# A change to a kernel

A Trainium2 kernel in Tile for eight cores. Each change is traced through the code before it is run; then its result is given, and at the end why.

## The reference

~~~python
import numpy as np
import jax
import jax.numpy as jnp
def _softmax(x, axis=-1):
    return jax.nn.softmax(x, axis=axis)
def _gelu(x):
    return jax.nn.gelu(x, approximate=True)
def _silu(x):
    return jax.nn.silu(x)
def _sigmoid(x):
    return jax.nn.sigmoid(x)
def _layernorm(x, axis=-1, eps=1e-05):
    m = jnp.mean(x, axis=axis, keepdims=True)
    v = jnp.var(x, axis=axis, keepdims=True)
    return (x - m) / jnp.sqrt(v + eps)
def _scatter_add(tgt, idx, src, axis=0):
    return tgt.at[idx].add(src)
def _segment_sum(src, seg, n):
    return jax.ops.segment_sum(src, seg, n)
kernel_name = 'mk_macaron_d1_jaxref_r8_2745a8'
def setup_float32(seed: int=0):
    np.random.seed(seed)
    _w = jnp.asarray
    def _L0_attn_setup():
        import jax, jax.numpy as jnp
        import numpy as np
        import math
        HIDDEN = 256
        NUM_HEADS = 16
        HEAD_SIZE = HIDDEN // NUM_HEADS
        BATCH = 2
        SEQ = 256
        key = jax.random.key(0)
        k_x, k_wq, k_bq, k_wo, k_bo = jax.random.split(key, 5)
        scale_in = 1.0 / math.sqrt(HIDDEN)
        return {'x': jax.random.normal(k_x, (BATCH, SEQ, HIDDEN), dtype=jnp.float32), 'Wqkv': jax.random.normal(k_wq, (HIDDEN, 3 * HIDDEN), dtype=jnp.float32) * scale_in, 'bqkv': jax.random.normal(k_bq, (3 * HIDDEN,), dtype=jnp.float32) * 0.01, 'Wo': jax.random.normal(k_wo, (HIDDEN, HIDDEN), dtype=jnp.float32) * scale_in, 'bo': jax.random.normal(k_bo, (HIDDEN,), dtype=jnp.float32) * 0.01}
    _L0_attn_in = _L0_attn_setup()
    def _L0_ffn_setup():
        import jax, jax.numpy as jnp
        import numpy as np
        HIDDEN = 256
        N_EXPERTS = 8
        N_SHARED = 2
        TOP_K = 2
        MOE_FF = 176
        SHARED_FF = N_SHARED * MOE_FF
        SCALE = 2.5
        BATCH, SEQ = (2, 128)
        key = jax.random.key(0)
        ks = jax.random.split(key, 8)
        s = 0.02
        return {'hidden_states': jax.random.normal(ks[0], (BATCH, SEQ, HIDDEN), jnp.float32), 'gate_w': jax.random.normal(ks[1], (N_EXPERTS, HIDDEN), jnp.float32) * s, 'shared_wg': jax.random.normal(ks[2], (SHARED_FF, HIDDEN), jnp.float32) * s, 'shared_wu': jax.random.normal(ks[3], (SHARED_FF, HIDDEN), jnp.float32) * s, 'shared_wd': jax.random.normal(ks[4], (HIDDEN, SHARED_FF), jnp.float32) * s, 'exp_wg': jax.random.normal(ks[5], (N_EXPERTS, MOE_FF, HIDDEN), jnp.float32) * s, 'exp_wu': jax.random.normal(ks[6], (N_EXPERTS, MOE_FF, HIDDEN), jnp.float32) * s, 'exp_wd': jax.random.normal(ks[7], (N_EXPERTS, HIDDEN, MOE_FF), jnp.float32) * s}
    _L0_ffn_in = _L0_ffn_setup()
    _d = {'L0_attn_x': _L0_attn_in['x'], 'L0_attn_Wqkv': _L0_attn_in['Wqkv'], 'L0_attn_bqkv': _L0_attn_in['bqkv'], 'L0_attn_Wo': _L0_attn_in['Wo'], 'L0_attn_bo': _L0_attn_in['bo'], 'L0_ffn_gate_w': _L0_ffn_in['gate_w'], 'L0_ffn_shared_wg': _L0_ffn_in['shared_wg'], 'L0_ffn_shared_wu': _L0_ffn_in['shared_wu'], 'L0_ffn_shared_wd': _L0_ffn_in['shared_wd'], 'L0_ffn_exp_wg': _L0_ffn_in['exp_wg'], 'L0_ffn_exp_wu': _L0_ffn_in['exp_wu'], 'L0_ffn_exp_wd': _L0_ffn_in['exp_wd']}
    _x0 = _d['L0_attn_x']
    _d['L0_attn_x'] = jax.random.normal(jax.random.fold_in(jax.random.key(0), 1), (4, 512, 256), dtype=_x0.dtype)
    del _x0
    return _d
def reference_float32(L0_attn_x, L0_attn_Wqkv, L0_attn_bqkv, L0_attn_Wo, L0_attn_bo, L0_ffn_gate_w, L0_ffn_shared_wg, L0_ffn_shared_wu, L0_ffn_shared_wd, L0_ffn_exp_wg, L0_ffn_exp_wu, L0_ffn_exp_wd):
    def _L0_attn_ref(x, Wqkv, bqkv, Wo, bo):
        import jax, jax.numpy as jnp
        import numpy as np
        import math
        HIDDEN = 256
        NUM_HEADS = 16
        HEAD_SIZE = HIDDEN // NUM_HEADS
        BATCH = 2
        SEQ = 256
        b, s, _ = x.shape
        kqv = x @ Wqkv + bqkv
        kqv = kqv.reshape(b, s, 3, NUM_HEADS, HEAD_SIZE)
        q = kqv[:, :, 0]
        k = kqv[:, :, 1]
        v = kqv[:, :, 2]
        scores = jnp.einsum('bsnh,btnh->bnst', k, q) / math.sqrt(HEAD_SIZE)
        ones = jnp.ones_like(scores)
        scores = jnp.triu(scores) + -10000.0 * jnp.tril(ones, k=-1)
        attn = jax.nn.softmax(scores, axis=2)
        out = jnp.einsum('bnkq,bknh->bqnh', attn, v)
        out = out.reshape(b, s, NUM_HEADS * HEAD_SIZE)
        return out @ Wo + bo
    def _L0_ffn_ref(hidden_states, gate_w, shared_wg, shared_wu, shared_wd, exp_wg, exp_wu, exp_wd):
        import jax, jax.numpy as jnp
        import numpy as np
        HIDDEN = 256
        N_EXPERTS = 8
        N_SHARED = 2
        TOP_K = 2
        MOE_FF = 176
        SHARED_FF = N_SHARED * MOE_FF
        SCALE = 2.5
        BATCH, SEQ = (2, 128)
        B, S, D = hidden_states.shape
        T = B * S
        xf = hidden_states.reshape(T, D)
        scores = jax.nn.sigmoid(xf @ gate_w.T)
        topk_w, topk_idx = jax.lax.top_k(scores, TOP_K)
        topk_w = topk_w / (topk_w.sum(axis=-1, keepdims=True) + 1e-20)
        topk_w = topk_w * SCALE
        shared_out = jax.nn.silu(xf @ shared_wg.T) * (xf @ shared_wu.T) @ shared_wd.T
        h = jax.nn.silu(jnp.einsum('td,efd->etf', xf, exp_wg)) * jnp.einsum('td,efd->etf', xf, exp_wu)
        all_out = jnp.einsum('etf,edf->etd', h, exp_wd)
        picked = all_out[topk_idx, jnp.arange(T)[:, None]]
        routed_out = (topk_w[..., None] * picked).sum(axis=1)
        return (shared_out + routed_out).reshape(B, S, D)
    x = L0_attn_x
    x = x + 0.5 * _L0_ffn_ref(_layernorm(x, axis=-1), L0_ffn_gate_w, L0_ffn_shared_wg, L0_ffn_shared_wu, L0_ffn_shared_wd, L0_ffn_exp_wg, L0_ffn_exp_wu, L0_ffn_exp_wd)
    x = x + _L0_attn_ref(_layernorm(x, axis=-1), L0_attn_Wqkv, L0_attn_bqkv, L0_attn_Wo, L0_attn_bo)
    x = x + 0.5 * _L0_ffn_ref(_layernorm(x, axis=-1), L0_ffn_gate_w, L0_ffn_shared_wg, L0_ffn_shared_wu, L0_ffn_shared_wd, L0_ffn_exp_wg, L0_ffn_exp_wu, L0_ffn_exp_wd)
    return x
_drawn_inputs = setup_float32
def setup_float32(seed=0):
    import zlib
    import numpy as np
    out = dict(_drawn_inputs(seed))
    spreads = {}
    factors = {'L0_attn_bqkv': 4.878,
     'L0_attn_bo': 5.872,
     'L0_ffn_gate_w': 8.569,
     'L0_ffn_shared_wg': 2.893,
     'L0_ffn_shared_wu': 2.862,
     'L0_ffn_shared_wd': 2.857,
     'L0_ffn_exp_wg': 2.721,
     'L0_ffn_exp_wu': 2.692,
     'L0_ffn_exp_wd': 2.679}
    for name, (base, spread) in spreads.items():
        noise = np.random.default_rng([zlib.crc32(name.encode()), seed]).standard_normal(out[name].shape)
        drawn = base * np.exp(spread * noise) if base else spread * noise
        out[name] = jnp.asarray(drawn.astype(out[name].dtype))
    for name, factor in factors.items():
        out[name] = (out[name] * factor).astype(out[name].dtype)
    return out
def setup_inputs():
    return {k: jnp.asarray(v).astype(jnp.bfloat16) for k, v in setup_float32(0).items()}
def reference(**inputs):
    out = reference_float32(**{k: v.astype(jnp.float32) for k, v in inputs.items()})
    return jax.tree.map(lambda v: v.astype(jnp.bfloat16), out)
~~~

## The kernel

This version passes the check below.

~~~python
import contextlib
import numpy as np
import ml_dtypes
import concourse.bass as bass
import concourse.tile as tile
from concourse import mybir
from concourse.kernels.custom_comms.operand import DstId, remote_transfer
from concourse.libnrt import (
    PhysicalAddress,
    get_dma_mask_from_physical,
    logical_to_physical_core_id,
)
from concourse.masks import make_identity
F32 = mybir.dt.float32
BF = mybir.dt.bfloat16
ALU = mybir.AluOpType
ACT = mybir.ActivationFunctionType
AX = mybir.AxisListType
PSUM = bass.MemoryType.PSUM
LNEXP = "natural_log_exp_and_others"
NODE = 128
FF = 1408
FFT = 1760
NCH = 14
def input_shard_spec():
    return {"L0_attn_x": (("core_a", "core_b"), None, None)}
def _target(arm, rank):
    lg = arm.logical - arm.logical % 8 + rank
    ph = logical_to_physical_core_id(lg, arm.node_id_4, trn_type="TRN2")
    src = arm.pa.phys
    return PhysicalAddress.from_phys(ph), get_dma_mask_from_physical(src, ph)
def kernel(tc: tile.TileContext, ins: dict, outs: list) -> None:
    nc = tc.nc
    v, s, g, t, sy = nc.vector, nc.scalar, nc.gpsimd, nc.tensor, nc.sync
    out = outs[0]
    x_in = ins["L0_attn_x"]
    jreg = sy.partition_id() % 2
    u = np.arange(64)
    m = np.zeros((2, 128, 64), np.float32)
    for j in range(2):
        m[j, 0:64] = u[:, None] <= u[None, :]
        m[j, 64:128] = (u[:, None] <= u[None, :]) if j == 1 else (u[:, None] < u[None, :])
    mask_d = nc.inline_tensor(m.astype(ml_dtypes.bfloat16), name="maskc")
    with (
        tc.tile_pool(name="const", bufs=1) as cp,
        tc.tile_pool(name="big", bufs=1) as bp,
        tc.tile_pool(name="work", bufs=3) as wk,
        tc.tile_pool(name="ps", bufs=1, space=PSUM) as ps,
    ):
        def p_tile(dt=F32):
            return ps.tile([128, 512 if dt == F32 else 1024], dt, name="ps", tag="P", bufs=8)
        def run(*gens):
            gens = list(gens)
            while gens:
                gens = [q for q in gens if next(q, gens) is not gens]
        st_ = contextlib.ExitStack()
        E = mybir.EngineType
        st_.enter_context(tc.manual_schedule(engines={E.Activation, E.PE, E.DVE, E.Pool}))
        s.preload_act_table(ACT.Silu)
        idf = cp.tile([128, 128], F32, name="idf")
        make_identity(nc, idf[:])
        idb = cp.tile([128, 128], BF, name="idb")
        v.tensor_copy(out=idb[:], in_=idf[:])
        ones = cp.tile([128, 128], BF, name="ones")
        v.memset(ones[:], 1.0)
        mhalf = cp.tile([128, 1], F32, name="mhalf")
        v.memset(mhalf[:], -0.5)
        tops = []
        for i in range(4):
            top = cp.tile([128, 8], F32, name=f"top{i}")
            v.memset(top[:], -1.0)
            tops.append(top)
        x0 = bp.tile([128, 2, 256], BF, name="x0")
        sy.dma_start(
            out=x0[:],
            in_=x_in[0].rearrange("(k p j) d -> j p k d", k=2, p=128)[bass.ds(jreg, 1)],
        )
        gw = cp.tile([8, 256], BF, name="gw")
        s.dma_start(out=gw[:], in_=ins["L0_ffn_gate_w"][:, :])
        wS, wE = {}, {}
        for nm in ("wg", "wu"):
            wS[nm] = bp.tile([128, 2, 384], BF, name=nm + "S")
            wE[nm] = bp.tile([128, 2, FF], BF, name=nm + "E")
            v.memset(wS[nm][:, :, 352:], 0.0)
        for nm in ("wg", "wu"):
            sy.dma_start_transpose(out=wS[nm][:, :, 0:352], in_=ins["L0_ffn_shared_" + nm][:, :])
        for nm in ("wg", "wu"):
            sy.dma_start_transpose(
                out=wE[nm][:], in_=ins["L0_ffn_exp_" + nm].rearrange("e f d -> (e f) d")
            )
        wdn = bp.tile([128, 8, 2, 176], BF, name="wdn")
        sy.dma_start(out=wdn[:], in_=ins["L0_ffn_exp_wd"].rearrange("e (p r) f -> p e (r f)", r=2))
        sdn = bp.tile([128, 2, 352], BF, name="sdn")
        sy.dma_start(out=sdn[:], in_=ins["L0_ffn_shared_wd"].rearrange("(p r) f -> p r f", r=2))
        wqkv = bp.tile([128, 2, 768], BF, name="wqkv")
        sy.dma_start(out=wqkv[:], in_=ins["L0_attn_Wqkv"].rearrange("(k p) f -> p k f", p=128))
        wo = bp.tile([128, 2, 256], BF, name="wo")
        sy.dma_start(out=wo[:], in_=ins["L0_attn_Wo"].rearrange("(k p) f -> p k f", p=128))
        brow = cp.tile([1, 768], BF, name="brow")
        sy.dma_start(out=brow[:], in_=ins["L0_attn_bqkv"].rearrange("(o f) -> o f", o=1))
        bo = cp.tile([1, 256], BF, name="bo")
        sy.dma_start(out=bo[:], in_=ins["L0_attn_bo"].rearrange("(o f) -> o f", o=1))
        mask = cp.tile([128, 64], BF, name="mask")
        sy.dma_start(out=mask[:], in_=mask_d[bass.ds(jreg, 1)].rearrange("o p f -> (o p) f"))
        wop = bp.tile([128, 4, 256], BF, name="wop")
        g.memset(wop[:].bitcast(F32), 0.0)
        qw = bp.tile([128, 2, 2, 16, 32], BF, name="qw")
        g.memset(qw[:].bitcast(F32), 0.0)
        Vp = bp.tile([128, 4, 16, 32], BF, name="Vp")
        v.memset(Vp[:].bitcast(F32), 0.0)
        bpad = cp.tile([1, 2, 16, 32], BF, name="bpad")
        v.memset(bpad[:].bitcast(F32), 0.0)
        wdT = bp.tile([128, NCH, 256], BF, name="wdT")
        v.memset(wdT[96:128, 2, :].bitcast(F32), 0.0)
        for j in range(4):
            sy.dma_start(
                out=wop[32 * j : 32 * j + 16, :, :],
                in_=ins["L0_attn_Wo"].rearrange("(c j i) d -> j i c d", j=4, i=16)[j],
            )
        gwT = cp.tile([128, 2, 8], F32, name="gwT")
        p = p_tile(BF)
        for k in range(2):
            t.transpose(p[:, k * 8 : k * 8 + 8], gw[:, k * 128 : (k + 1) * 128], idb[0:8, 0:8])
        v.tensor_copy(out=gwT[:], in_=p[:, 0:16].rearrange("p (k e) -> p k e", k=2))
        def norm(x, xn):
            st = wk.tile([128, 6], F32, name="st")
            mv = wk.tile([128, 2], F32, name="mv")
            rs = wk.tile([128, 1], F32, name="rs")
            v.bn_stats(out=st[:], in_=x)
            v.bn_aggr(out=mv[:], in_=st[:])
            v.tensor_scalar(out=rs[:], in0=mv[:, 1:2], scalar1=1e-5, scalar2=None, op0=ALU.add)
            g.tensor_tensor(out=rs[:], in0=rs[:], in1=mhalf[:], op=ALU.pow)
            yield
            v.tensor_scalar(out=xn, in0=x, scalar1=mv[:, 0:1], scalar2=rs[:], op0=ALU.subtract, op1=ALU.mult)
        def ln_logits(x, xT, out):
            xn = wk.tile([128, 256], F32, name="xn")
            yield from norm(x, xn[:])
            p = p_tile()
            for k in range(2):
                t.transpose(p[:, k * 128 : (k + 1) * 128], xn[:, k * 128 : (k + 1) * 128], idf[:])
            yield
            pv = p[:, 0:256].rearrange("p (k f) -> p k f", k=2)
            x32 = wk.tile([128, 2, 128], F32, name="x32")
            v.tensor_copy(out=xT, in_=pv)
            s.copy(out=x32[:], in_=pv)
            yield
            p = p_tile()
            for k in range(2):
                t.matmul(p[:, 0:8], lhsT=x32[:, k, :], rhs=gwT[:, k, :], start=(k == 0), stop=(k == 1))
            sl = wk.tile([128, 8], F32, name="sl")
            s.activation(out=sl[:], in_=p[:, 0:8], func=ACT.Silu)
            out.extend((p[:, 0:8], sl))
        def each(n, shape, dt, nm):
            return [wk.tile(shape, dt, name=f"{nm}{i}") for i in range(n)]
        def route(lg):
            n = len(lg)
            r = range(n)
            sc, m8, rest = (each(n, [128, 8], F32, nm) for nm in ("sc", "m8", "rest"))
            den, w, w16 = each(n, [128, 1], F32, "den"), each(n, [128, 8], F32, "w"), each(n, [128, 8, 16], BF, "w16")
            tp = [tops.pop() for _ in r]
            for i in r:
                v.tensor_scalar(out=sc[i][:], in0=lg[i][0], scalar1=1e-30, scalar2=None, op0=ALU.add)
            for i in r:
                v.reciprocal(out=sc[i][:], in_=sc[i][:])
            for i in r:
                v.tensor_tensor(out=sc[i][:], in0=sc[i][:], in1=lg[i][1][:], op=ALU.mult)
            for i in r:
                v.max(out=m8[i][:], in_=sc[i][:])
            for i in r:
                v.tensor_copy(out=tp[i][:, 0:2], in_=m8[i][:, 0:2])
                v.tensor_scalar(
                    out=den[i][:], in0=m8[i][:, 0:1], scalar1=m8[i][:, 1:2], scalar2=1e-20, op0=ALU.add, op1=ALU.add
                )
            for i in r:
                v.match_replace(out=rest[i][:], in_to_replace=tp[i][:], in_values=sc[i][:], imm_value=0.0)
                v.reciprocal(out=den[i][:], in_=den[i][:])
            for i in r:
                v.tensor_tensor(out=w[i][:], in0=sc[i][:], in1=rest[i][:], op=ALU.subtract)
            for i in r:
                v.tensor_scalar(
                    out=w16[i][:],
                    in0=w[i][:].unsqueeze(2).broadcast_to((128, 8, 16)),
                    scalar1=den[i][:],
                    scalar2=1.25,
                    op0=ALU.mult,
                    op1=ALU.mult,
                )
            return w16
        def spread(w16, wb):
            p = p_tile(BF)
            n = len(w16)
            for i in range(n):
                t.transpose(p[:, i * 128 : (i + 1) * 128], w16[i][:].rearrange("p e i -> p (e i)"), idb[:])
            v.tensor_copy(out=wb, in_=p[:, 0 : n * 128])
        def prep_d():
            wdr = bp.tile([128, 2, FF], BF, name="wdr")
            for r in range(2):
                v.tensor_copy(out=wdr[:, r, :].rearrange("p (e f) -> p e f", e=8), in_=wdn[:, :, r, :])
            yield
            for c0 in (3, 7, 11, 0):
                cs = range(c0, {0: 3, 3: 7, 7: 11, 11: 14}[c0])
                p = p_tile(BF)
                for c in cs:
                    for r in range(2):
                        o = ((c - c0) * 2 + r) * 128
                        if c < 3:
                            n = min(128, 352 - c * 128)
                            src = sdn[:, r, c * 128 : c * 128 + n]
                        else:
                            n = 128
                            src = wdr[:, r, c - 3 : FF : 11]
                        t.transpose(p[0:n, o : o + 128], src, idb[:])
                for c in ([0, 1], [2]) if c0 == 0 else (list(cs),):
                    n = 96 if c == [2] else 128
                    src = p[0:n, (c[0] - c0) * 256 : (c[-1] + 1 - c0) * 256].rearrange(
                        "p (c r d) -> p c r d", r=2, d=128
                    )
                    dst = wdT[0:n, c[0] : c[-1] + 1, :].rearrange("p c (d r) -> p c r d", r=2)
                    if c0 == 0:
                        v.tensor_scalar(out=dst, in0=src, scalar1=0.5, scalar2=None, op0=ALU.mult)
                    else:
                        s.copy(out=dst, in_=src)
                yield
        ORDER = (*range(3, NCH), 0, 1, 2)
        def w_chunk(nm, c, k):
            if c < 3:
                return wS[nm][:, k, c * 128 : (c + 1) * 128]
            return wE[nm][:, k, c - 3 : FF : 11]
        def mm_chunks(wn, cs, xT, n):
            P = p_tile()
            for i, c in enumerate(cs):
                for k in range(2):
                    t.matmul(
                        P[:, i * n : (i + 1) * n], lhsT=w_chunk(wn, c, k), rhs=xT[:, k, :], start=(k == 0), stop=(k == 1)
                    )
            return P
        def weigh(sg, cs, wb, n, eng=v):
            i0 = sum(c < 3 for c in cs)
            if i0 < len(cs):
                eng.tensor_tensor(
                    out=sg[:, i0 : len(cs), :],
                    in0=sg[:, i0 : len(cs), :],
                    in1=wb.unsqueeze(1).broadcast_to((128, len(cs) - i0, n)),
                    op=ALU.mult,
                )
        def down(hc, x, xo):
            po = p_tile()
            for i, c in enumerate(ORDER):
                t.matmul(po[:, 0:256], lhsT=hc(c), rhs=wdT[:, c, :], start=(i == 0), stop=(i == NCH - 1))
            yield
            v.tensor_tensor(out=xo, in0=po[:, 0:256], in1=x, op=ALU.add)
        def ffn(xT, wb, hs):
            for ti in range(4):
                cs = range(4 * ti, min(4 * ti + 4, NCH))
                n = len(cs)
                P = mm_chunks("wg", cs, xT, 128)
                sg = wk.tile([128, 4, 128], BF, name="sg")
                s.activation(out=sg[:, 0:n, :].rearrange("p i f -> p (i f)"), in_=P[:, 0 : n * 128], func=ACT.Silu)
                P = mm_chunks("wu", cs, xT, 128)
                weigh(sg, cs, wb, 128)
                h = wk.tile([128, 4, 128], BF, name=f"h{ti}", bufs=2)
                v.tensor_tensor(
                    out=h[:, 0:n, :].rearrange("p i f -> p (i f)"),
                    in0=P[:, 0 : n * 128],
                    in1=sg[:, 0:n, :].rearrange("p i f -> p (i f)"),
                    op=ALU.mult,
                )
                hs.append(h)
                yield
        bcol = cp.tile([128, 8], F32, name="bcol")
        bob = cp.tile([128, 256], F32, name="bob")
        bvc = cp.tile([128, 2], BF, name="bvc")
        def prep_q():
            for qk in range(2):
                g.tensor_copy(
                    out=qw[:, :, qk, :, 0:16],
                    in_=wqkv[:, :, qk * 256 : (qk + 1) * 256].rearrange("p k (h n) -> p k h n", h=16),
                )
            g.tensor_copy(
                out=bpad[:, :, :, 0:16], in_=brow[:, 0:512].rearrange("o (q h n) -> o q h n", q=2, h=16)
            )
        def prep_b():
            pb = p_tile()
            bpv = bpad[:].rearrange("o q h n -> o (q h n)")
            for c in range(8):
                t.matmul(
                    pb[:, c : c + 1], lhsT=bpv[:, c * 128 : (c + 1) * 128], rhs=ones[0:1, 0:1], start=True, stop=True
                )
            for c in range(2):
                t.matmul(
                    pb[:, 8 + c : 9 + c],
                    lhsT=brow[:, 512 + c * 128 : 512 + (c + 1) * 128],
                    rhs=ones[0:1, 0:1],
                    start=True,
                    stop=True,
                )
            s.copy(out=bcol[:], in_=pb[:, 0:8])
            s.copy(out=bvc[:], in_=pb[:, 8:10])
        def prep_o():
            pb3 = p_tile()
            for c in range(2):
                t.matmul(
                    pb3[:, 0:256],
                    lhsT=bvc[:, c : c + 1].broadcast_to((128, 128)),
                    rhs=wo[:, c, :],
                    start=(c == 0),
                    stop=False,
                )
            t.matmul(pb3[:, 0:256], lhsT=ones[0:1, :], rhs=bo[:], start=False, stop=True)
            s.copy(out=bob[:], in_=pb3[:, 0:256])
        x1 = [bp.tile([128, 256], F32, name=f"x1{b}") for b in range(2)]
        x2 = [bp.tile([128, 256], F32, name=f"x2{b}") for b in range(2)]
        xT2 = [bp.tile([128, 2, 128], BF, name=f"xTb{b}") for b in range(2)]
        xTp = [bp.tile([128, 2, 128], BF, name=f"xTp{b}") for b in range(2)]
        def norm2(b):
            xn = wk.tile([128, 256], BF, name="xnb")
            yield from norm(x1[b][:], xn[:])
            yield
            p = p_tile(BF)
            for k in range(2):
                t.transpose(p[:, k * 128 : (k + 1) * 128], xn[:, k * 128 : (k + 1) * 128], idb[:])
            v.tensor_copy(out=xT2[b][:], in_=p[:, 0:256].rearrange("p (k f) -> p k f", k=2))
        def send2(b, cc):
            for arm in tc.SwitchCoreId([mybir.EngineType.Pool], n=4 * NODE):
                pa, mk = _target(arm, (arm.logical % 8) ^ 1)
                assert mk == 0xFFFF, mk
                cc.remote_dma(
                    xTp[b][:], xT2[b][:], remote_sem=cc.sems[b], pid=pa.pnc, routing_id=pa.rid, dma_engine_mask=mk
                )
            cc.wait_inc(cc.sems[b], 16, acquire=[xTp[b][:]])
        qT = [bp.tile([128, 4, 128], BF, name=f"qT{b}") for b in range(2)]
        kT = [bp.tile([128, 4, 2, 2, 64], BF, name=f"kT{b}") for b in range(2)]
        oT = [bp.tile([128, 4, 128], BF, name=f"oT{b}") for b in range(2)]
        def proj(b, peer):
            qwv = qw[:].rearrange("p k q h n -> p k q (h n)")
            src = (xTp if peer else xT2)[b]
            for qk in (1,) if peer else (0, 1):
                P = p_tile()
                for c in range(4):
                    for k in range(2):
                        t.matmul(
                            P[:, c * 128 : (c + 1) * 128],
                            lhsT=qwv[:, k, qk, c * 128 : (c + 1) * 128],
                            rhs=src[:, k, :],
                            start=(k == 0),
                            stop=(k == 1),
                        )
                pin = P[:].rearrange("p (c f) -> p c f", c=4)
                bias = bcol[:, 4 * qk : 4 * qk + 4].unsqueeze(2).broadcast_to((128, 4, 128))
                if qk:
                    v.tensor_tensor(
                        out=kT[b][:, :, :, peer, :],
                        in0=pin.rearrange("p c (k f) -> p c k f", k=2),
                        in1=bias.rearrange("p c (k f) -> p c k f", k=2),
                        op=ALU.add,
                    )
                else:
                    v.tensor_tensor(out=qT[b][:], in0=pin, in1=bias, op=ALU.add)
                yield
            P = p_tile()
            o = 64 * peer
            for kb in range(2):
                for k in range(2):
                    t.matmul(
                        P[o : o + 64, kb * 256 : (kb + 1) * 256],
                        lhsT=src[:, k, kb * 64 : (kb + 1) * 64],
                        rhs=wqkv[:, k, 512:768],
                        start=(k == 0),
                        stop=(k == 1),
                    )
            s.copy(
                out=Vp[o : o + 64, 2 * b : 2 * b + 2, :, 0:16],
                in_=P[o : o + 64, :].rearrange("p (k h n) -> p k h n", k=2, h=16),
            )
        mk4 = mask[:].unsqueeze(1).broadcast_to((128, 4, 64))
        mk2 = mask[:].unsqueeze(1).broadcast_to((128, 2, 64))
        def smm(dst, b, c, j, kb):
            sl = slice(32 * j, 32 * j + 32)
            q0 = 64 if kb == 2 * b + 1 else 0
            t.matmul(
                dst,
                lhsT=kT[kb // 2][sl, c, kb % 2].rearrange("p o f -> p (o f)"),
                rhs=qT[b][sl, c, q0:128],
                start=True,
                stop=True,
            )
        def exp_tiles(Ps, nz, w, masked, mk, nm):
            pts = []
            for j in range(4):
                pt = wk.tile([128, 512], BF, name=f"{nm}{j}", bufs=2)
                if nz > 1:
                    s.activation(
                        out=pt[:].rearrange("p (z f) -> p z f", z=nz)[:, :, 0:w],
                        in_=Ps[j][:].rearrange("p (z f) -> p z f", z=nz)[:, :, 0:w],
                        func=ACT.Exp,
                        scale=0.25,
                    )
                else:
                    s.activation(out=pt[:, 0:w], in_=Ps[j][:, 0:w], func=ACT.Exp, scale=0.25)
                dg = pt[:, masked:512].rearrange("p (z f) -> p z f", f=128)[:, :, 0:64]
                v.tensor_tensor(out=dg, in0=dg, in1=mk, op=ALU.mult)
                pts.append(pt)
            return pts
        def att0(c2):
            Ps = [p_tile() for _ in range(4)]
            for z in range(2):
                for kb in range(2):
                    for j in range(4):
                        o = z * 256 + kb * 128
                        smm(Ps[j][:, o : o + 128 - 64 * kb], 0, 2 * c2 + z, j, kb)
            return exp_tiles(Ps, 2, 192, 0, mk4, "pa")
        def pv0(c, pts):
            z = (c % 2) * 256
            pv(0, c, lambda j, kb: pts[j][:, z + kb * 128 : z + kb * 128 + 128 - 64 * kb])
        def att1(c):
            Ps = [p_tile() for _ in range(4)]
            for kb in range(4):
                for j in range(4):
                    smm(Ps[j][:, kb * 128 : kb * 128 + (64 if kb == 3 else 128)], 1, c, j, kb)
            return exp_tiles(Ps, 1, 448, 256, mk2, "pb")
        def pv1(c, pts):
            pv(1, c, lambda j, kb: pts[j][:, kb * 128 : kb * 128 + (64 if kb == 3 else 128)])
        def pv(b, c, p_of):
            os_ = p_tile()
            nk = 2 * b + 2
            for sm in range(2):
                for kb in range(nk):
                    q0 = 64 if kb == nk - 1 else 0
                    for j in range(4):
                        t.matmul(
                            os_[32 * j : 32 * j + 32, sm * 128 + q0 : (sm + 1) * 128],
                            lhsT=ones[:, 0:32] if sm else Vp[:, kb, 4 * c + j, :],
                            rhs=p_of(j, kb),
                            start=(kb == 0),
                            stop=(kb == nk - 1),
                            skip_group_check=True,
                        )
            rec = wk.tile([128, 128], F32, name="rec")
            v.reciprocal(out=rec[:], in_=os_[:, 128:256])
            v.tensor_tensor(out=oT[b][:, c, :], in0=os_[:, 0:128], in1=rec[:], op=ALU.mult)
        def out_proj(b):
            pw = p_tile()
            for c in range(4):
                t.matmul(pw[:, 0:256], lhsT=oT[b][:, c, :], rhs=wop[:, c, :], start=(c == 0), stop=(c == 3))
            v.tensor_tensor(out=x2[b][:], in0=pw[:, 0:256], in1=x1[b][:], op=ALU.add)
        every = [bp.tile([128, 8, 256], BF, name=f"every{b}") for b in range(2)]
        def gather(b, cc):
            ev = every[b]
            for arm in tc.SwitchCoreId([mybir.EngineType.Pool], n=4 * NODE):
                pa, mk = _target(arm, 0)
                r = arm.logical % 8
                if r:
                    cc.remote_dma(
                        ev[:, r, :],
                        ev[:, 0, :],
                        remote_sem=cc.sems[b],
                        pid=pa.pnc,
                        routing_id=pa.rid,
                        dma_engine_mask=mk,
                    )
                else:
                    cc.wait_entry_barrier(synchronizes=[ev[:, 1:, :]])
                    tot = 0
                    for q in range(1, 8):
                        ph = logical_to_physical_core_id(arm.logical + q, arm.node_id_4, trn_type="TRN2")
                        tot += bin(get_dma_mask_from_physical(ph, arm.pa.phys)).count("1")
                    cc.wait_inc(cc.sems[b], tot, acquire=[ev[:, 1:, :]])
            with tc.If(sy.partition_id() == 0):
                ov = out.rearrange("b (k p j) d -> k p b (j d)", k=2, p=128)[b]
                ei = ev[:].rearrange("p (b j) d -> p b (j d)", j=2)
                for i in range(2):
                    sy.dma_start(out=ov[:, 2 * i : 2 * i + 2, :], in_=ei[:, 2 * i : 2 * i + 2, :])
        st2 = contextlib.ExitStack()
        xT1 = bp.tile([128, 2, 256], BF, name="xT1")
        wb1 = bp.tile([128, 256], BF, name="wb1")
        sg1 = bp.tile([128, NCH, 256], BF, name="sg1")
        hs1 = bp.tile([128, NCH, 256], BF, name="hs1")
        lg1 = [[], []]
        run(*(ln_logits(x0[:, b, :], xT1[:, :, b * 128 : (b + 1) * 128], lg1[b]) for b in range(2)))
        def pair(i):
            return range(2 * i, 2 * i + 2)
        def two(a, i):
            return a[:, 2 * i : 2 * i + 2, :]
        def gate1(i):
            P = mm_chunks("wg", pair(i), xT1, 256)
            s.activation(out=two(sg1, i).rearrange("p i f -> p (i f)"), in_=P[:], func=ACT.Silu)
        def up1(i):
            P = mm_chunks("wu", pair(i), xT1, 256)
            v.tensor_tensor(
                out=two(hs1, i).rearrange("p i f -> p (i f)"),
                in0=P[:],
                in1=two(sg1, i).rearrange("p i f -> p (i f)"),
                op=ALU.mult,
            )
        gate1(0)
        w16 = route(lg1)
        up1(0)
        for i in range(1, 6):
            gate1(i)
        spread(w16, wb1[:])
        gate1(6)
        for i in range(1, 7):
            weigh(two(sg1, i), pair(i), wb1[:], 256, v if i < 4 else g)
        pd = prep_d()
        for i in range(1, 7):
            up1(i)
            if i == 3:
                next(pd)
        prep_q()
        run(pd)
        s.preload_act_table(ACT.Exp)
        cc = st2.enter_context(
            tc.collective(replica_groups=[list(range(8))], shared_outs=[xTp[0][:], xTp[1][:]], sems=3)
        )
        passed = cc.remote_sem_update_broadcast(cc.sems[2]).ins
        n2 = [norm2(b) for b in range(2)]
        dn = [down(lambda c, o=o: hs1[:, c, o : o + 128], x0[:, b, :], x1[b][:]) for b, o in ((0, 0), (1, 128))]
        next(dn[0])
        run(dn[0])
        next(n2[0])
        prep_b()
        next(dn[1])
        next(n2[0])
        run(dn[1])
        run(n2[0])
        send2(0, cc)
        next(n2[1])
        pj = proj(0, 0)
        next(pj)
        next(n2[1])
        next(pj)
        run(n2[1])
        send2(1, cc)
        cc.wait_inc(cc.sems[2], passed.remote_sem_inc(), acquire=[xTp[1][:]])
        st2.close()
        run(pj)
        run(proj(0, 1))
        p0 = att0(0)
        run(proj(1, 0))
        p1 = att0(1)
        run(proj(1, 1))
        pv0(0, p0)
        q0 = att1(0)
        prep_o()
        for b in range(2):
            g.tensor_tensor(out=x1[b][:], in0=x1[b][:], in1=bob[:], op=ALU.add)
        pv0(1, p0)
        pv0(2, p1)
        q1 = att1(1)
        pv0(3, p1)
        pv1(0, q0)
        q2 = att1(2)
        out_proj(0)
        xT3 = [bp.tile([128, 2, 128], BF, name=f"xT3{b}") for b in range(2)]
        wb3 = [bp.tile([128, 128], BF, name=f"wb3{b}") for b in range(2)]
        lg3 = [[], []]
        l3 = [ln_logits(x2[b][:], xT3[b][:], lg3[b]) for b in range(2)]
        q3 = att1(3)
        s.preload_act_table(ACT.Silu)
        next(l3[0])
        pv1(1, q1)
        next(l3[0])
        pv1(2, q2)
        next(l3[0])
        pv1(3, q3)
        run(l3[0])
        hs = [[], []]
        f = [ffn(xT3[b], wb3[b][:], hs[b]) for b in range(2)]
        w16 = route(lg3[:1])
        out_proj(1)
        next(l3[1])
        spread(w16, wb3[0][:])
        next(f[0])
        next(l3[1])
        next(f[0])
        next(l3[1])
        next(f[0])
        run(l3[1])
        w16 = route(lg3[1:])
        run(f[0])
        dn = [
            down(lambda c, b=b: hs[b][c // 4][:, c % 4, :], x2[b][:], every[b][:, 0, :]) for b in range(2)
        ]
        spread(w16, wb3[1][:])
        next(dn[0])
        run(dn[0])
        cc = st2.enter_context(
            tc.collective(replica_groups=[list(range(8))], shared_outs=[e[:, 1:, :] for e in every], sems=2)
        )
        gather(0, cc)
        run(f[1])
        run(dn[1])
        st_.close()
        gather(1, cc)
        st2.close()
~~~

## The check

Each version is built for the chip and then run in the instruction-level simulator with its race detector on. The run must end, and the outputs must be finite and agree with the reference within bounds. A version can fail by a data race, a semaphore race, a deadlock, NaN or inf, wrong values, a read of memory that it has not written, or a refusal by the build. The simulator fills memory that was never written with NaN and refuses most reads of bytes that still belong to an earlier tile. Tile gives a tile its slot at its first write; tiles of one tag take their slots in the order in which the code first writes them, while other ready work may be reordered; a deadlock over slots is found when the kernel is built.

## Change 1, to the kernel above

~~~diff
--- before.py
+++ after.py
@@ -41,6 +41,13 @@
         m[j, 0:64] = u[:, None] <= u[None, :]
         m[j, 64:128] = (u[:, None] <= u[None, :]) if j == 1 else (u[:, None] < u[None, :])
     mask_d = nc.inline_tensor(m.astype(ml_dtypes.bfloat16), name="maskc")
+    f = np.zeros((2, 128, 2, 2, 128), np.float32)
+    for j in range(2):
+        for kb in range(2):
+            f[j, 64 * kb : 64 * kb + 64, 0, kb] = m[j].T
+        f[j, 64:128, 0, 0] = 1.0
+    f[:, :, 1] = -40000.0 * (1.0 - f[:, :, 0])
+    full_d = nc.inline_tensor(f, name="maskq")
     with (
         tc.tile_pool(name="const", bufs=1) as cp,
         tc.tile_pool(name="big", bufs=1) as bp,
@@ -66,7 +73,7 @@
         mhalf = cp.tile([128, 1], F32, name="mhalf")
         v.memset(mhalf[:], -0.5)
         tops = []
-        for i in range(4):
+        for i in range(6):
             top = cp.tile([128, 8], F32, name=f"top{i}")
             v.memset(top[:], -1.0)
             tops.append(top)
@@ -435,9 +442,58 @@
                             stop=(kb == nk - 1),
                             skip_group_check=True,
                         )
-            rec = wk.tile([128, 128], F32, name="rec")
-            v.reciprocal(out=rec[:], in_=os_[:, 128:256])
-            v.tensor_tensor(out=oT[b][:, c, :], in0=os_[:, 0:128], in1=rec[:], op=ALU.mult)
+            rec = recs[:, b, c, :]
+            v.reciprocal(out=rec, in_=os_[:, 128:256])
+            v.tensor_tensor(out=oT[b][:, c, :], in0=os_[:, 0:128], in1=rec, op=ALU.mult)
+        def in_range(b):
+            cl = wk.tile([128, 512], F32, name="cl", bufs=1)
+            r = recs[:, b].rearrange("p c f -> p (c f)")
+            g.tensor_scalar(out=cl[:], in0=r, scalar1=1e20, scalar2=1e30, op0=ALU.max, op1=ALU.min)
+            g.tensor_tensor(out=cl[:], in0=cl[:], in1=r, op=ALU.subtract)
+            g.tensor_scalar(out=cl[:], in0=cl[:], scalar1=1e38, scalar2=None, op0=ALU.mult)
+            g.tensor_tensor(out=oks[:, b, :], in0=cl[:], in1=cl[:], op=ALU.mult)
+        def count():
+            p = p_tile()
+            for b in range(2):
+                t.matmul(p[0:1, :], lhsT=ones[:, 0:1], rhs=oks[:, b, :], start=(b == 0), stop=(b == 1))
+            s.activation(out=okc[:], in_=p[0:1, :], func=ACT.Copy, accum_out=bad[:, 0:1])
+        def attend_max(b, fm):
+            nk = 2 * b + 2
+            w = nk * 128
+            for c in range(4):
+                pts = []
+                for j in range(4):
+                    sl = slice(32 * j, 32 * j + 32)
+                    P = p_tile()
+                    for kb in range(nk):
+                        t.matmul(
+                            P[:, kb * 128 : (kb + 1) * 128],
+                            lhsT=qT[b][sl, c, :],
+                            rhs=kT[kb // 2][sl, c, kb % 2].rearrange("p o f -> p (o f)"),
+                            start=True,
+                            stop=True,
+                        )
+                    sc = wk.tile([128, 512], F32, name="scm", bufs=2)
+                    s.copy(out=sc[:, 0:w], in_=P[:, 0:w])
+                    dg = sc[:, w - 256 : w]
+                    v.tensor_tensor(out=dg, in0=dg, in1=fm[:, 0, :], op=ALU.mult)
+                    v.tensor_tensor(out=dg, in0=dg, in1=fm[:, 1, :], op=ALU.add)
+                    mx = wk.tile([128, 1], F32, name="mx", bufs=2)
+                    v.reduce_max(out=mx[:], in_=sc[:, 0:w], axis=AX.X)
+                    v.tensor_scalar(out=mx[:], in0=mx[:], scalar1=-0.25, scalar2=None, op0=ALU.mult)
+                    pm = wk.tile([128, 512], BF, name="pm", bufs=2)
+                    s.activation(out=pm[:, 0:w], in_=sc[:, 0:w], func=ACT.Exp, scale=0.25, bias=mx[:])
+                    T = p_tile(BF)
+                    for kb in range(nk):
+                        t.transpose(T[:, kb * 128 : (kb + 1) * 128], pm[:, kb * 128 : (kb + 1) * 128], idb[:])
+                    pt = wk.tile([128, 512], BF, name=f"pt{j}", bufs=2)
+                    v.tensor_copy(out=pt[:, 0:w], in_=T[:, 0:w])
+                    pts.append(pt)
+                pv(b, c, lambda j, kb: pts[j][:, kb * 128 + (64 if kb == nk - 1 else 0) : (kb + 1) * 128])
+        recs = bp.tile([128, 2, 4, 128], F32, name="recs")
+        oks = bp.tile([128, 2, 512], BF, name="oks")
+        okc = cp.tile([1, 512], F32, name="okc")
+        bad = cp.tile([1, 1], F32, name="bad")
         def out_proj(b):
             pw = p_tile()
             for c in range(4):
@@ -560,6 +616,7 @@
         next(l3[0])
         pv1(1, q1)
         next(l3[0])
+        in_range(0)
         pv1(2, q2)
         next(l3[0])
         pv1(3, q3)
@@ -569,6 +626,7 @@
         w16 = route(lg3[:1])
         out_proj(1)
         next(l3[1])
+        in_range(1)
         spread(w16, wb3[0][:])
         next(f[0])
         next(l3[1])
@@ -577,19 +635,36 @@
         next(f[0])
         run(l3[1])
         w16 = route(lg3[1:])
+        count()
         run(f[0])
-        dn = [
-            down(lambda c, b=b: hs[b][c // 4][:, c % 4, :], x2[b][:], every[b][:, 0, :]) for b in range(2)
-        ]
+        def down3(b):
+            return down(lambda c: hs[b][c // 4][:, c % 4, :], x2[b][:], every[b][:, 0, :])
         spread(w16, wb3[1][:])
-        next(dn[0])
-        run(dn[0])
+        run(down3(0))
         cc = st2.enter_context(
             tc.collective(replica_groups=[list(range(8))], shared_outs=[e[:, 1:, :] for e in every], sems=2)
         )
+        nbad = nc.values_load(
+            bad[0:1, 0:1].bitcast(mybir.dt.int32), skip_runtime_bounds_check_because="only compared with 0"
+        )
+        with tc.If(nbad != 0, preferred_fallthrough_block=False):
+            fm = bp.tile([128, 2, 256], F32, name="fm")
+            sy.dma_start(out=fm[:], in_=full_d[bass.ds(jreg, 1)].rearrange("o p z k f -> (o p) z (k f)"))
+            s.preload_act_table(ACT.Exp)
+            for b in range(2):
+                attend_max(b, fm)
+                out_proj(b)
+            s.preload_act_table(ACT.Silu)
+            for b in range(2):
+                lg = []
+                run(ln_logits(x2[b][:], xT3[b][:], lg))
+                spread(route([lg]), wb3[b][:])
+            hs[0].clear()
+            run(ffn(xT3[0], wb3[0][:], hs[0]))
+            run(down3(0))
         gather(0, cc)
         run(f[1])
-        run(dn[1])
+        run(down3(1))
         st_.close()
         gather(1, cc)
         st2.close()
~~~

### Trace

1. The diff, hunk by hunk.
   - New fp32 host array `f` (2,128,2,2,128), exported as `full_d`.
   - `tops` grows from 4 to 6.
   - `pv` writes its reciprocal into `recs[:, b, c, :]` instead of a `rec` tile.
   - New functions: `in_range` (GpSimd; tag `cl`; buffers `recs`, `oks`), `count` (one P bank, `okc`, `bad`), and `attend_max` (tags `scm`, `mx`, `pm`, `pt0..3`, tag P).
   - New buffers: `recs`, `oks`, `okc`, `bad`.
   - Calls: `in_range(0)` before `pv1(2, q2)`, `in_range(1)` after `out_proj(1)`, `count()` after the last `route`.
   - `dn` becomes `down3(b)`.
   - After the second collective is entered, `nbad` is loaded, and a `tc.If(nbad != 0...)` redoes attention for `b` = 0 and 1 and the FFN for `b` = 0.

2. Mask. `m[j].T` is (64,128) and fills `f[j, 64*kb:64*kb+64, 0, kb]`, which is (64,128). For kb=0, queries 64..127 get 1.0. For kb=1, queries 0..63 stay 0. That is the causal rule over the last two key blocks, with the columns ordered own 64 then peer 64, like `kT`'s `(o f)`. Plane 1 is 0 or -40000, which is finite. The DMA view gives [128, 2, 256] for `fm`, so the shapes agree.

3. `tops.pop()` trips. `route(lg1)` takes 2, `lg3[:1]` takes 1, `lg3[1:]` takes 1, and the two routes inside the If take 1 each. That is 6 of 6, so no pop meets an empty list.

4. Does `in_range(b)` read `recs` before it is written? `pv0(0)` to `pv0(3)` all stand before `in_range(0)`, and `pv1(0)` to `pv1(3)` before `in_range(1)`. Each writes one c of 128 columns, so all 512 columns have a writer. `recs` is bound before the first `pv` call. The GpSimd operands are all in SBUF, which its lack of PSUM access requires.

5. `in_range` with real numbers. A reciprocal of a softmax sum comes in. With up to 512 keys and exponents of moderate scores, r lies roughly between 1e-4 and 10.
   - `scalar1=1e20, scalar2=1e30, op0=ALU.max, op1=ALU.min`: max(0.01, 1e20) = 1e20, and min with 1e30 leaves 1e20.
   - The subtract gives 1e20 - 0.01 = 1e20.
   - `scalar1=1e38 ... op0=ALU.mult`: 1e20 * 1e38 = 1e58, above the fp32 maximum of 3.4e38, so `cl` holds +inf.
   - The square into bf16 `oks` is +inf.

   Could an ordinary r escape? Only r inside [1e20, 1e30] gives zero, which needs a sum below 1e-20. Each query's own key is unmasked, so that would need a score so negative that its exp is about 1e-20. Ordinary data does not do that. So every element of `cl` and `oks` becomes inf on every schedule.

6. `count`. `ones[:, 0:1]` is the stationary operand and `oks[:, b, :]` the moving one, 512 columns in one bank, with start on b=0 and stop on b=1. The sum of positive infs is +inf, with no inf - inf. The ACT Copy writes inf to `okc` and accumulates inf into `bad`. As int32, `bad` is 0x7f800000, not 0, so the branch is taken. `bad` and `okc` are written before the load. No NaN appears, but infinities pass through GpSimd, PE, PSUM and ACT.

7. The branch runs, so is its arithmetic right? `lhsT=qT[b][sl, c, :]` puts queries on partitions and keys on columns, K=32 at row tile j. Each j has its own P tile, so different row tiles do not access the same bank at the same time, which the Trainium skill's PSUM page demands. For b=0, w=256 and `dg` is all of it. For b=1, w=512 and `dg` covers kb=2,3. Masked scores become -40000 and their exp is 0. The maximum is removed through the bias `mx`, scaled by -0.25 against `scale=0.25`. `pm` is transposed to key by query, and `pt` is sliced from query 64 for the last kb, as `pv` expects. This is sound.

8. Slots in the branch. Each j takes one P and one T bank, both freed by their copies, and `pv` takes one, within 8 banks. `pt{j}` has 2 buffers: c=2 reuses c=0's after its `pv`, which already precedes it. `h0..h3` have 2 slots: the first `ffn` holds one, the branch the other, and `f[1]` takes the first again after the earlier `down3(0)`. No cycle is seen.

9. State after the branch. `out_proj(b)` adds `x1[b]`, which already holds `bob` exactly once. `x2`, `xT3` and `wb3` are rewritten, `hs[0].clear()` empties the list, and `down3(0)` rewrites `every[0][:, 0, :]` before `gather(0)` sends it. `f[1]` was never advanced before the If, so it reads the rewritten `xT3[1]` and `wb3[1]`, and `down3(1)` reads the new `x2[1]`. Exp and Silu sets are preloaded around their uses. Outputs should be finite and close to the reference.

10. `values_load` reads `bad` after ACT's write, a dependency that Tile tracks. The collective is entered before the If, but its `remote_dma` calls all follow it. The branch touches only `every[0][:, 0, :]`, outside `shared_outs`. No unordered pair is found.

11. Weighing. Slots, masks, pops, ordering and branch arithmetic close. The one remaining fact is step 5: with a lower clamp of 1e20, normal reciprocals give 1e58, so inf is produced in `cl` at the first `in_range(0)`, on every core and schedule, and carried through `oks`, `count` and `bad`. If infinities on the way are tolerated, the fallback would give right values. A check that treats inf on the way as a failure stops in that first `in_range(0)`, before anything else can go wrong. The forecast is inf on the way, with a pass as the alternative.

Verdict before the run: it produces NaN or inf (chance of passing: 33 in 100).

### Result

The version produced NaN or inf.

~~~text
concourse.bass_interp.WorkerFailure: Worker process crashed during simulation: 1 (exit code 1), 2 (exit code 1), 4 (exit code 1), 5 (exit code 1), 6 (exit code 1), 7 (exit code 1), 8 (exit code 1)
Worker 1 raised bass_rust.NonfiniteError: cl_1974 has 65536 nonfinite elements, 100%
(The other workers' errors are in this exception's `raised`, and on stderr.)
~~~

## Trying a fix

Step 5 found it: `scalar1=1e20` lifts every ordinary reciprocal, and the multiply by 1e38 overflows. Worker 1's `cl_1974` has 65536 nonfinite elements, 128 × 512, hence 100%. The lower bound must lie below ordinary reciprocals; 1e-30 mirrors the upper bound.

~~~diff
--- before.py
+++ after.py
@@ -449,5 +449,5 @@
             cl = wk.tile([128, 512], F32, name="cl", bufs=1)
             r = recs[:, b].rearrange("p c f -> p (c f)")
-            g.tensor_scalar(out=cl[:], in0=r, scalar1=1e20, scalar2=1e30, op0=ALU.max, op1=ALU.min)
+            g.tensor_scalar(out=cl[:], in0=r, scalar1=1e-30, scalar2=1e30, op0=ALU.max, op1=ALU.min)
             g.tensor_tensor(out=cl[:], in0=cl[:], in1=r, op=ALU.subtract)
             g.tensor_scalar(out=cl[:], in0=cl[:], scalar1=1e38, scalar2=None, op0=ALU.mult)
~~~

Ordinary reciprocals now pass both clamps unchanged, so the subtraction gives exact zero, as do `oks` and `bad`, and the fallback is skipped. A reciprocal of 0 still gives 1e8 and then 1e16, which stays finite and nonzero. No space is added. The remaining risk is a fault the first hid, around `values_load`, the untaken `If` or the later sends; steps 8 to 10 found none, so a pass is likely. Chance of passing: 82 in 100.

The patched version passed the check.

The pass confirms that the lower clamp was the fault, and the patch cures it: the range test stays whole, with no order added and nothing given up. By the arithmetic `bad` is now 0 and the branch is skipped, so this run does not test the fallback's values, nor the claim that a reciprocal of 0 gives 1e16. The patched version was not run on a chip. A reciprocal above 1e30 would still overflow the multiply by 1e38, since the smallest fp32 step there is already far above 1; the passing run met none.

## Why change 1 failed

The deciding rule comes from the code's arithmetic and from the message: here the simulator rejects the nonfinite `cl`, even though its values would only steer a branch. Before the change, `pv` used its reciprocal directly, and nothing amplified it.

On a chip the infs would only reach `cl`, `oks`, `count`'s PSUM tile, `okc` and `bad`, making `nbad` nonzero, and the `tc.If` would recompute attention with the maximum subtracted (not run), so only the checker objects.

The trace in hindsight. Step 5 decided it. Its range "between 1e-4 and 10" was an estimate, but any ordinary value far below 1e20 gives the same result. Step 11 left open whether inf on the way is tolerated; the result settles that it is not. The message lists seven workers, without worker 3, so "on every core" is supported by the arithmetic and not by the list. Step 8 was tested by the build, which includes the branch and reported no deadlock over slots. The values claimed in steps 7 and 9 were not tested by the failing run, which stopped earlier; with `bad` at 0 the patched version would not take the branch either.

To carry over. When a change adds a range test that amplifies a clamp difference, put an ordinary value through both bounds and the multiplier: a lower bound above normal values makes every normal element fail the test, and overflow if the difference times the multiplier exceeds the fp32 maximum.
